# A change to a kernel

A Trainium2 kernel in Tile for eight cores. Each change is traced through the code before it is run; then its result is given, and at the end why.

## The inputs

From the reference program:

~~~python
kernel_name = 'mk_prb_d1_jaxref_r2_76ea37'
_drawn_inputs = setup_float32
def setup_float32(seed: int=0):
    np.random.seed(seed)
    _w = jnp.asarray
    def _L0_attn_setup():
        import jax, jax.numpy as jnp
        import numpy as np
        HEADS = 8
        KS = 4
        ST = 2
        key = jax.random.key(0)
        k1, k2, k3, k4 = jax.random.split(key, 4)
        B, L, C = (8, 1024, 512)
        s = C ** (-0.5)
        x = jax.random.normal(k1, (B, L, C), dtype=jnp.float32)
        w_qkv = jax.random.normal(k2, (C, 3 * C), dtype=jnp.float32) * s
        w_out = jax.random.normal(k3, (C, C), dtype=jnp.float32) * s
        b_out = jax.random.normal(k4, (C,), dtype=jnp.float32)
        return {'x': x, 'w_qkv': w_qkv, 'w_out': w_out, 'b_out': b_out}
    _L0_attn_in = _L0_attn_setup()
    def _L0_ffn_setup():
        import jax, jax.numpy as jnp
        import numpy as np
        BLOCK = 16
        _GRID = jnp.array([0.0, 0.5, 1.0, 1.5, 2.0, 3.0, 4.0, 6.0], dtype=jnp.float32)
        _MID = jnp.array([0.25, 0.75, 1.25, 1.75, 2.5, 3.5, 5.0], dtype=jnp.float32)
        def fp4_quant_dequant(x):
            shape = x.shape
            xb = x.reshape(shape[:-1] + (shape[-1] // BLOCK, BLOCK))
            scale = jnp.max(jnp.abs(xb), axis=-1, keepdims=True) / 6.0
            scale = jnp.maximum(scale, jnp.float32(1e-12))
            xn = xb / scale
            idx = jnp.searchsorted(_MID, jnp.abs(xn))
            q = _GRID[idx] * jnp.sign(xn) * scale
            return q.reshape(shape)
        def fp4_linear(x, w):
            xq = fp4_quant_dequant(x)
            wq = fp4_quant_dequant(w)
            return jnp.einsum('bsk,nk->bsn', xq, wq)
        key = jax.random.key(0)
        k1, k2, k3, k4 = jax.random.split(key, 4)
        H, I = (512, 1408)
        x = jax.random.normal(k1, (4, 2048, H), dtype=jnp.float32)
        w_gate = jax.random.normal(k2, (I, H), dtype=jnp.float32) * 0.02
        w_up = jax.random.normal(k3, (I, H), dtype=jnp.float32) * 0.02
        w_down = jax.random.normal(k4, (H, I), dtype=jnp.float32) * 0.02
        return {'x': x, 'w_gate': w_gate, 'w_up': w_up, 'w_down': w_down}
    _L0_ffn_in = _L0_ffn_setup()
    _d = {'L0_attn_x': _L0_attn_in['x'], 'L0_attn_w_qkv': _L0_attn_in['w_qkv'], 'L0_attn_w_out': _L0_attn_in['w_out'], 'L0_attn_b_out': _L0_attn_in['b_out'], 'L0_ffn_w_gate': _L0_ffn_in['w_gate'], 'L0_ffn_w_up': _L0_ffn_in['w_up'], 'L0_ffn_w_down': _L0_ffn_in['w_down']}
    _x0 = _d['L0_attn_x']
    _d['L0_attn_x'] = jax.random.normal(jax.random.fold_in(jax.random.key(0), 1), (8, 1024, 512), dtype=_x0.dtype)
    del _x0
    return _d
def setup_float32(seed=0):
    import zlib
    import numpy as np
    out = dict(_drawn_inputs(seed))
    spreads = {}
    factors = {}
    for name, (base, spread) in spreads.items():
        noise = np.random.default_rng([zlib.crc32(name.encode()), seed]).standard_normal(out[name].shape)
        drawn = base * np.exp(spread * noise) if base else spread * noise
        out[name] = jnp.asarray(drawn.astype(out[name].dtype))
    for name, factor in factors.items():
        out[name] = (out[name] * factor).astype(out[name].dtype)
    return out
def setup_inputs():
    return {k: jnp.asarray(v).astype(jnp.bfloat16) for k, v in setup_float32(0).items()}
~~~

## The kernel

This version passes the check below.

~~~python
import concourse.bass as bass
import concourse.tile as tile
from concourse import mybir
A = mybir.AluOpType
AF = mybir.ActivationFunctionType
AX = mybir.AxisListType
bf = mybir.dt.bfloat16
f32 = mybir.dt.float32
f16 = mybir.dt.float16
u16 = mybir.dt.uint16
_CORES = ("core_a", "core_b", "hbm")
SCALE = 512.0 ** -0.5
EPS = 1e-5
def input_shard_spec():
    return {
        "L0_attn_x": (_CORES, None, None),
        "L0_ffn_w_gate": (_CORES, None),
        "L0_ffn_w_up": (_CORES, None),
        "L0_ffn_w_down": (_CORES, None),
    }
def kernel(tc: tile.TileContext, ins: dict, outs: list) -> None:
    nc = tc.nc
    V, S, G, T = nc.vector, nc.scalar, nc.gpsimd, nc.tensor
    x = ins["L0_attn_x"].rearrange("b (t p) c -> p (b t) c", p=128)
    wqkv = ins["L0_attn_w_qkv"].rearrange("(k p) n -> p k n", p=128)
    wout = ins["L0_attn_w_out"].rearrange("(k p) n -> p k n", p=128)
    bout = ins["L0_attn_b_out"]
    wg, wu, wd = ins["L0_ffn_w_gate"], ins["L0_ffn_w_up"], ins["L0_ffn_w_down"]
    ov = outs[0].rearrange("b (t p) c -> p b t c", p=128)
    groups = [list(range(8))]
    with (
        tc.sbuf_pool(name="cst", bufs=1) as P,
        tc.sbuf_pool(name="wk", bufs=2) as WK,
        tc.psum_pool(name="ps", bufs=2) as PS,
    ):
        X = P.tile([128, 8, 512], bf, name="X")
        W = P.tile([128, 4, 1536], bf, name="W")
        WO = P.tile([128, 4, 512], bf, name="WO")
        WLQ = P.tile([128, 8192], bf, name="WLQ", tag="P64")
        WL, WQ = WLQ[:, 0:2240], WLQ[:, 2240:4480]
        y_w = WLQ[:, 4480:6720].bitcast(f16).rearrange("p (b e) -> p b e", e=16)
        bb = P.tile([128, 512], bf, name="bb")
        nc.sync.dma_start(out=X[:, 0, :], in_=x[:, 0, :])
        nc.sync.dma_start(out=WL[:, 0:512], in_=wg[0:128, :])
        nc.sync.dma_start(out=WL[0:48, 512:1024], in_=wg[128:176, :])
        nc.sync.dma_start(out=WL[48:128, 512:1024], in_=wu[0:80, :])
        nc.sync.dma_start(out=WL[0:96, 1024:1536], in_=wu[80:176, :])
        nc.sync.dma_start(out=WL[96:128, 1024:1536], in_=wu[0:32, :])
        nc.sync.dma_start(out=WL[0:64, 1536:2240], in_=wd[:, 0:704])
        nc.sync.dma_start(out=WL[64:128, 1536:2240], in_=wd[:, 704:1408])
        nc.sync.dma_start(out=X[:, 1, :], in_=x[:, 1, :])
        nc.sync.dma_start(out=W[:, :, 1024:1536], in_=wqkv[:, :, 1024:1536])
        for t in range(2, 8):
            nc.sync.dma_start(out=X[:, t, :], in_=x[:, t, :])
        nc.sync.dma_start(out=W[:, :, 0:1024], in_=wqkv[:, :, 0:1024])
        nc.sync.dma_start(out=bb[:], in_=bout[:].partition_broadcast(128))
        nc.sync.dma_start(out=WO[:], in_=wout)
        ident = P.tile([128, 128], bf, name="ident")
        G.memset(ident[:], 0.0)
        G.affine_select(out=ident[:], in_=ident[:], pattern=[[-1, 128]], compare_op=A.not_equal,
                        fill=1.0, base=0, channel_multiplier=1)
        eps = P.tile([128, 1], f32, name="eps")
        V.memset(eps[:], EPS)
        hot = P.tile([128, 32], f32, name="hot")
        G.memset(hot[:], 1.0)
        G.affine_select(out=hot[:], in_=hot[:], pattern=[[-4, 32]], compare_op=A.is_ge,
                        fill=0.0, base=0, channel_multiplier=1)
        G.affine_select(out=hot[:], in_=hot[:], pattern=[[4, 32]], compare_op=A.is_ge,
                        fill=0.0, base=3, channel_multiplier=-1)
        hot8 = P.tile([128, 8], f32, name="hot8")
        V.tensor_reduce(out=hot8[:], in_=hot[:].rearrange("p (c g) -> p g c", g=8), axis=AX.X, op=A.add)
        hot16 = P.tile([128, 16], f32, name="hot16")
        V.tensor_reduce(out=hot16[:], in_=hot[:].rearrange("p (c g) -> p g c", g=16), axis=AX.X, op=A.add)
        mneg = P.tile([128, 64, 8], bf, name="mneg")
        V.tensor_scalar(out=mneg[:], in0=hot8[:].unsqueeze(1).to_broadcast([128, 64, 8]),
                        scalar1=1.0, scalar2=1e30, op0=A.subtract, op1=A.mult)
        m01 = P.tile([128, 16, 4], bf, name="m01")
        V.tensor_copy(out=m01[:], in_=hot16[:].unsqueeze(2).to_broadcast([128, 16, 4]))
        r4 = P.tile([128, 4, 32], f32, name="r4")
        G.memset(r4[:], 0.0)
        G.affine_select(out=r4[:], in_=r4[:], pattern=[[-1, 4], [-4, 32]], compare_op=A.not_equal,
                        fill=1.0, base=0, channel_multiplier=1)
        res = P.tile([128, 4], f32, name="res")
        V.tensor_reduce(out=res[:], in_=r4[:], axis=AX.X, op=A.add)
        wide = P.tile([128, 136], bf, name="wide")
        G.memset(wide[:], 0.0)
        G.affine_select(out=wide[:], in_=wide[:], pattern=[[-1, 136]], compare_op=A.not_equal,
                        fill=1.0, base=4, channel_multiplier=1)
        sel = P.tile([128, 4, 136], bf, name="sel")
        for j in range(4):
            V.tensor_scalar(out=sel[:, j, :], in0=wide[:], scalar1=res[:, j:j + 1], scalar2=None, op0=A.mult)
        def quant(dst, src, nb, tag):
            am = WK.tile([128, nb], f32, name="am", tag="am" + tag, bufs=1 if tag == "w" else 2)
            V.tensor_reduce(out=am[:], in_=src.rearrange("p (b e) -> p b e", e=16), axis=AX.X,
                            op=A.max, apply_absolute_value=True)
            b1 = 1 if tag == "w" else 2
            ti = WK.tile([128, nb], f32, name="ti", tag="ti" + tag, bufs=b1)
            V.tensor_scalar(out=ti[:], in0=am[:], scalar1=2.0 ** 14 / 6.0, scalar2=2.0 ** 14 * 1e-12,
                            op0=A.mult, op1=A.max)
            iv = WK.tile([128, nb], f32, name="iv", tag="iv" + tag, bufs=b1)
            V.reciprocal(out=iv[:], in_=ti[:])
            y = y_w if tag == "w" else WK.tile([128, nb, 16], f16, name="y", tag="y" + tag, bufs=b1)
            V.tensor_tensor(out=y[:], in0=src.rearrange("p (b e) -> p b e", e=16),
                            in1=iv[:].unsqueeze(2).to_broadcast([128, nb, 16]), op=A.mult)
            yb = y[:].rearrange("p b e -> p (b e)").bitcast(u16)
            V.tensor_scalar(out=yb, in0=yb, scalar1=255, scalar2=None, op0=A.add)
            V.tensor_scalar(out=yb, in0=yb, scalar1=0xFE00, scalar2=None, op0=A.bitwise_and)
            G.tensor_tensor(out=dst.rearrange("p (b e) -> p b e", e=16), in0=y[:],
                            in1=ti[:].unsqueeze(2).to_broadcast([128, nb, 16]), op=A.mult)
        xnT = P.tile([128, 4, 1024], bf, name="xnT")
        xqT = P.tile([128, 4, 1024], bf, name="xqT")
        def layernorm(t):
            st = WK.tile([128, 6], f32, name="st")
            V.bn_stats(out=st[:], in_=X[:, t, :])
            mv = WK.tile([128, 2], f32, name="mv")
            V.bn_aggr(out=mv[:], in_=st[:])
            sd = WK.tile([128, 1], f32, name="sd")
            S.activation(out=sd[:], in_=mv[:, 1:2], func=AF.Sqrt, bias=eps[:], scale=1.0)
            rs = WK.tile([128, 1], f32, name="rs")
            V.reciprocal(out=rs[:], in_=sd[:])
            xn = WK.tile([128, 512], bf, name="xn", bufs=8)
            V.tensor_scalar(out=xn[:], in0=X[:, t, :], scalar1=mv[:, 0:1], scalar2=rs[:],
                            op0=A.subtract, op1=A.mult)
            tp = PS.tile([128, 8, 128], bf, name="tp")
            for k in range(4):
                T.transpose(tp[:, k, :], xn[:, 128 * k:128 * k + 128], ident[:])
            S.copy(out=xnT[:, :, 128 * t:128 * t + 128], in_=tp[:, 0:4, :])
            return xn
        def xquant(t, xn):
            xq = WK.tile([128, 512], bf, name="xq")
            quant(xq[:], xn[:], 32, "x")
            tp = PS.tile([128, 8, 128], bf, name="tp")
            for k in range(4):
                T.transpose(tp[:, k, :], xq[:, 128 * k:128 * k + 128], ident[:])
            S.copy(out=xqT[:, :, 128 * t:128 * t + 128], in_=tp[:, 0:4, :])
        xns = {0: layernorm(0)}
        quant(WQ, WL, 140, "w")
        GUs = P.tile([128, 4, 352], bf, name="GUs")
        WDs = P.tile([128, 11, 64], bf, name="WDs")
        GU = P.tile([128, 8, 4, 352], bf, name="GU")
        WD = P.tile([128, 8, 11, 64], bf, name="WD")
        for rt in range(3):
            n = 128 if rt < 2 else 96
            tp = PS.tile([128, 8, 128], bf, name="tp")
            for k in range(4):
                T.transpose(tp[:, k, :], WQ[:, 512 * rt + 128 * k:512 * rt + 128 * k + 128], ident[:])
            V.tensor_copy(out=GUs[:, :, 128 * rt:128 * rt + n], in_=tp[:, 0:4, 0:n])
        tp = PS.tile([128, 8, 128], bf, name="tp")
        for m in range(5):
            T.transpose(tp[:, m, :], WQ[:, 1536 + 128 * m:1664 + 128 * m], ident[:])
        for hh in range(2):
            T.transpose(tp[64 * hh:64 * hh + 64, 5, 0:64], WQ[64 * hh:64 * hh + 64, 2176:2240],
                        ident[64 * hh:64 * hh + 64, 64 * hh:64 * hh + 64])
        V.tensor_copy(out=WDs[:, 0:10, :].rearrange("p (h m) f -> p h m f", h=2),
                      in_=tp[:, 0:5, :].rearrange("p m (h f) -> p h m f", h=2))
        V.tensor_copy(out=WDs[:, 10, :], in_=tp[:, 5, 0:64])
        for dst, src, pat in ((GU, GUs, "R p k f -> S p R k f"), (WD, WDs, "R p k f -> S p R k f")):
            with tc.collective(replica_groups=groups, shared_outs=[dst[:]], sems=1) as cc:
                inc = cc.remote_dma_broadcast_einops(dst[:], src[:], remote_sem=cc.sems[0], repeat=pat)
                cc.wait_inc(cc.sems[0], inc, acquire=[dst[:]])
        xb = P.tile([128, 8, 512], f32, name="xb")
        cnt = P.tile([128, 3], f32, name="cnt")
        G.memset(cnt[:], 2.0)
        G.memset(cnt[0:2, 0:1], 1.0)
        G.affine_select(out=cnt[:, 2:3], in_=cnt[:, 2:3], pattern=[[0, 1]], compare_op=A.is_ge,
                        fill=1.0, base=125, channel_multiplier=-1)
        bc = P.tile([128, 3, 512], bf, name="bc")
        for c in range(3):
            G.tensor_scalar(out=bc[:, c, :], in0=bb[:], scalar1=cnt[:, c:c + 1], scalar2=1.0,
                            op0=A.mult, op1=A.mult)
        for t in range(8):
            c = 0 if t == 0 else 2 if t == 7 else 1
            G.tensor_tensor(out=xb[:, t, :], in0=X[:, t, :], in1=bc[:, c, :], op=A.add)
        QK = P.tile([128, 2, 4, 1032], bf, name="QK", tag="QK")
        VE = P.tile([128, 8, 512], bf, name="VE")
        VO = P.tile([128, 8, 512], bf, name="VO")
        G.memset(QK[:, :, :, 1024:1032], 0.0)
        G.memset(VO[96:128, 7, :], 0.0)
        for t in range(1, 8):
            xns[t] = layernorm(t)
        for u in range(4):
            pr = PS.tile([128, 2, 512], f32, name="pr")
            for a in range(2):
                t = 2 * u + a
                for k in range(4):
                    T.matmul(pr[:, a, :], lhsT=xnT[:, k, 128 * t:128 * t + 128], rhs=W[:, k, 1024:1536],
                             start=k == 0, stop=k == 3)
            S.copy(out=VE[:, 2 * u:2 * u + 2, :], in_=pr[:])
        nc.sync.dma_start(out=VO[0:126, :, :], in_=VE[2:128, :, :])
        nc.sync.dma_start(out=VO[126:128, 0:7, :], in_=VE[0:2, 1:8, :])
        for hf in range(2):
            for hp in range(4):
                pr = PS.tile([128, 2, 512], f32, name="pr")
                for a in range(2):
                    for k in range(4):
                        T.matmul(pr[:, a, :], lhsT=W[:, k, 512 * a + 128 * hp:512 * a + 128 * hp + 128],
                                 rhs=xnT[:, k, 512 * hf:512 * hf + 512], start=k == 0, stop=k == 3)
                S.copy(out=QK[:, :, hp, 512 * hf:512 * hf + 512], in_=pr[:])
        for t in range(8):
            xquant(t, xns[t])
        oT = P.tile([128, 4, 1024], bf, name="oT")
        P64 = P.tile([128, 2, 64, 16, 4], bf, name="P64", tag="P64")
        for hf in range(2):
            Sc = WK.tile([128, 64, 4], f32, name="Sc")
            for ps in range(2):
                pr = PS.tile([128, 2, 512], f32, name="pr")
                for hb in range(2):
                    T.matmul(pr[:, hb, :], lhsT=ident[:], rhs=mneg[:].rearrange("p a b -> p (a b)"),
                             start=True, stop=False, skip_group_check=True)
                for tl in range(4):
                    for hp in range(4):
                        for hb in range(2):
                            for b in range(4):
                                t0 = 512 * hf + 128 * tl + 32 * b + 2 * ps
                                c0 = (tl * 4 + hp) * 32
                                T.matmul(
                                    pr[32 * b:32 * b + 32, hb, c0:c0 + 32].rearrange("p (i g) -> p i g", i=4),
                                    lhsT=QK[64 * hb:64 * hb + 64, 0, hp, t0:t0 + 32],
                                    rhs=QK[64 * hb:64 * hb + 64, 1, hp, t0:t0 + 32].rearrange("p (g i) -> p i g", i=4),
                                    start=False, stop=True, skip_group_check=True)
                V.tensor_reduce(out=Sc[:, 32 * ps:32 * ps + 32, :].rearrange("p t i -> p (t i)"),
                                in_=pr[:].rearrange("p h (n g) -> p (h n) g", g=8), axis=AX.X, op=A.max)
            mx = WK.tile([128, 64], f32, name="mx")
            V.tensor_reduce(out=mx[:], in_=Sc[:], axis=AX.X, op=A.max)
            V.tensor_tensor(out=Sc[:], in0=Sc[:], in1=mx[:].unsqueeze(2).to_broadcast([128, 64, 4]), op=A.subtract)
            Ex = WK.tile([128, 64, 4], f32, name="Ex")
            S.activation(out=Ex[:], in_=Sc[:], func=AF.Exp, scale=SCALE)
            sm = WK.tile([128, 64], f32, name="sm")
            V.tensor_reduce(out=sm[:], in_=Ex[:], axis=AX.X, op=A.add)
            V.reciprocal(out=sm[:], in_=sm[:])
            Pc = WK.tile([128, 4, 64], bf, name="Pc")
            V.tensor_tensor(out=Pc[:].rearrange("p i t -> p t i"), in0=Ex[:],
                            in1=sm[:].unsqueeze(2).to_broadcast([128, 64, 4]), op=A.mult)
            pt = PS.tile([128, 512], f32, name="acc")
            ptv = pt[:, 0:256].rearrange("p (t j) -> p t j", j=4)
            for j in range(4):
                for i in range(4):
                    o = 4 - (i - j)
                    T.matmul(ptv[:, :, j], lhsT=sel[:, j, o:o + 128], rhs=Pc[:, i, :],
                             start=i == 0, stop=i == 3)
            PTb = WK.tile([128, 64, 4], bf, name="PTb")
            V.tensor_copy(out=PTb[:], in_=ptv)
            V.tensor_tensor(out=P64[:, hf, :, :, :],
                            in0=PTb[:].unsqueeze(2).to_broadcast([128, 64, 16, 4]),
                            in1=m01[:].unsqueeze(1).to_broadcast([128, 64, 16, 4]), op=A.mult)
        for ps in range(2):
            vt = VE if ps == 0 else VO
            for tp2 in range(4):
                pr = PS.tile([128, 2, 512], f32, name="pr")
                for tl2 in range(2):
                    t = 2 * tp2 + tl2
                    hf, tl = t // 4, t % 4
                    for hp in range(4):
                        for hb in range(2):
                            for r in range(2):
                                c0 = (tl2 * 4 + hp) * 64
                                ti = ((ps * 2 + hb) * 4 + tl) * 4 + hp
                                T.matmul(pr[64 * hb:64 * hb + 64, r, c0:c0 + 64],
                                         lhsT=vt[64 * r:64 * r + 64, t, 128 * hp + 64 * hb:128 * hp + 64 * hb + 64],
                                         rhs=P64[64 * r:64 * r + 64, hf, ti, :, :].rearrange("p g j -> p (g j)"),
                                         start=True, stop=True, skip_group_check=True)
                for tl2 in range(2):
                    t = 2 * tp2 + tl2
                    src = pr[:, :, 256 * tl2:256 * tl2 + 256].rearrange("p r (h q) -> p h r q", h=4)
                    if ps == 0:
                        S.copy(out=oT[:, :, 128 * t:128 * t + 128].rearrange("p h (r q) -> p h r q", r=2), in_=src)
                    elif t < 7:
                        d = oT[:, :, 128 * t + 2:128 * t + 130].rearrange("p h (r q) -> p h r q", r=2)
                        V.tensor_tensor(out=d, in0=src, in1=d, op=A.add)
                    else:
                        for r, n in ((0, 64), (1, 60)):
                            d = oT[:, :, 898 + 64 * r:898 + 64 * r + n]
                            V.tensor_tensor(out=d, in0=src[:, :, r, 0:n], in1=d, op=A.add)
        EV = P.tile([128, 2, 8, 512], bf, name="EV", tag="QK")
        for t in range(8):
            tok = slice(128 * t, 128 * t + 128)
            h = WK.tile([128, 1408], bf, name="h")
            for c in range(4):
                pr = PS.tile([128, 2, 512], f32, name="pr")
                for k in range(4):
                    for a in range(2):
                        T.matmul(pr[:, a, 0:352].rearrange("p (r f) -> p r f", r=2),
                                 lhsT=xqT[:, k, tok], rhs=GU[:, 2 * c:2 * c + 2, k, 176 * a:176 * a + 176],
                                 start=k == 0, stop=k == 3)
                s = WK.tile([128, 352], bf, name="s")
                S.activation(out=s[:], in_=pr[:, 0, 0:352], func=AF.Silu)
                V.tensor_tensor(out=h[:, 352 * c:352 * c + 352], in0=pr[:, 1, 0:352], in1=s[:], op=A.mult)
            hq = h
            quant(hq[:], h[:], 88, "h")
            hT = WK.tile([128, 11, 128], bf, name="hT")
            hq2 = hq[:].rearrange("p (h f) -> p h f", h=2)
            for part in (range(0, 6), range(6, 11)):
                tp = PS.tile([128, 8, 128], bf, name="tp")
                for n, ch in enumerate(part):
                    if ch < 10:
                        T.transpose(tp[:, n, :], hq2[:, ch // 5, 128 * (ch % 5):128 * (ch % 5) + 128], ident[:])
                    else:
                        for hh in range(2):
                            T.transpose(tp[64 * hh:64 * hh + 64, n, :], hq2[:, hh, 640:704], ident[:])
                if part[0] == 0:
                    V.tensor_copy(out=hT[:, 0:6, :], in_=tp[:, 0:6, :])
                else:
                    S.copy(out=hT[:, 6:11, :], in_=tp[:, 0:5, :])
            acc = PS.tile([128, 512], f32, name="acc")
            for hp in range(4):
                T.matmul(acc[:], lhsT=oT[:, hp, tok], rhs=WO[:, hp, :], start=hp == 0, stop=False)
            for ch in range(11):
                T.matmul(acc[:].rearrange("p (r f) -> p r f", r=8), lhsT=hT[:, ch, :], rhs=WD[:, :, ch, :],
                         start=False, stop=ch == 10)
            ot = WK.tile([128, 512], bf, name="ot")
            V.tensor_tensor(out=ot[:], in0=acc[:], in1=xb[:, t, :], op=A.add)
            ev = EV[:, t % 2, :, :]
            with tc.collective(replica_groups=groups, shared_outs=[ev], sems=1) as cc:
                inc = cc.remote_dma_broadcast_einops(ev, ot[:], remote_sem=cc.sems[0], repeat="R p f -> S p R f")
                cc.wait_inc(cc.sems[0], inc, acquire=[ev])
            nc.sync.dma_start(out=ov[:, :, t, :], in_=ev)
~~~

## The check

Each version is built for the chip and then run in the instruction-level simulator with its race detector on. The run must end, and the outputs must be finite and agree with the reference within bounds. A version can fail by a data race, a semaphore race, a deadlock, NaN or inf, wrong values, a read of memory that it has not written, or a refusal by the build. The simulator fills memory that was never written with NaN and refuses most reads of bytes that still belong to an earlier tile. Tile gives a tile its slot at its first write; tiles of one tag take their slots in the order in which the code first writes them, while other ready work may be reordered; a deadlock over slots is found when the kernel is built. The race detector takes semaphore waits and drains, with what follows from them, as order. Queue order serves between TensorE's matmuls and transposes, except in the row-tile case below; on another engine it does not order a compute instruction's write after an earlier compute instruction's read, whatever the distance. It also counts as data races, when nothing orders them, two engines on one PSUM bank and 32-partition quadrant, reads included; two matmuls from different row tiles of one tiling mode into one bank and quadrant; and two Pool instructions in which different Q7 cores both read or both write the same 16 partitions, the cores being counted from each operand's start partition. A wait on an engine's compute instruction covers its earlier compute instructions. Most reads of SBUF or PSUM bytes last written under another tensor's name are refused, padding included.

## Change 1, to the kernel above

~~~diff
--- before.py
+++ after.py
@@ -38,21 +38,21 @@
         WO = P.tile([128, 4, 512], bf, name="WO")
         WLQ = P.tile([128, 8192], bf, name="WLQ", tag="P64")
         WL, WQ = WLQ[:, 0:2240], WLQ[:, 2240:4480]
-        y_w = WLQ[:, 4480:6720].bitcast(f16).rearrange("p (b e) -> p b e", e=16)
+        y_w = WLQ[:, 4480:6720].bitcast(f16)
         bb = P.tile([128, 512], bf, name="bb")
-        nc.sync.dma_start(out=X[:, 0, :], in_=x[:, 0, :])
+        for t in range(3):
+            nc.sync.dma_start(out=X[:, t, :], in_=x[:, t, :])
+        nc.sync.dma_start(out=W[:, :, 1024:1536], in_=wqkv[:, :, 1024:1536])
+        for t in range(3, 8):
+            nc.sync.dma_start(out=X[:, t, :], in_=x[:, t, :])
         nc.sync.dma_start(out=WL[:, 0:512], in_=wg[0:128, :])
         nc.sync.dma_start(out=WL[0:48, 512:1024], in_=wg[128:176, :])
         nc.sync.dma_start(out=WL[48:128, 512:1024], in_=wu[0:80, :])
         nc.sync.dma_start(out=WL[0:96, 1024:1536], in_=wu[80:176, :])
         nc.sync.dma_start(out=WL[96:128, 1024:1536], in_=wu[0:32, :])
+        nc.sync.dma_start(out=W[:, :, 0:1024], in_=wqkv[:, :, 0:1024])
         nc.sync.dma_start(out=WL[0:64, 1536:2240], in_=wd[:, 0:704])
         nc.sync.dma_start(out=WL[64:128, 1536:2240], in_=wd[:, 704:1408])
-        nc.sync.dma_start(out=X[:, 1, :], in_=x[:, 1, :])
-        nc.sync.dma_start(out=W[:, :, 1024:1536], in_=wqkv[:, :, 1024:1536])
-        for t in range(2, 8):
-            nc.sync.dma_start(out=X[:, t, :], in_=x[:, t, :])
-        nc.sync.dma_start(out=W[:, :, 0:1024], in_=wqkv[:, :, 0:1024])
         nc.sync.dma_start(out=bb[:], in_=bout[:].partition_broadcast(128))
         nc.sync.dma_start(out=WO[:], in_=wout)
         ident = P.tile([128, 128], bf, name="ident")
@@ -89,96 +89,57 @@
         sel = P.tile([128, 4, 136], bf, name="sel")
         for j in range(4):
             V.tensor_scalar(out=sel[:, j, :], in0=wide[:], scalar1=res[:, j:j + 1], scalar2=None, op0=A.mult)
-        def quant(dst, src, nb, tag):
-            am = WK.tile([128, nb], f32, name="am", tag="am" + tag, bufs=1 if tag == "w" else 2)
+        def quant(dst, src, y, nb, tag):
+            b1 = 1 if tag == "w" else 2
+            am = WK.tile([128, nb], f32, name="am", tag="am" + tag, bufs=b1)
             V.tensor_reduce(out=am[:], in_=src.rearrange("p (b e) -> p b e", e=16), axis=AX.X,
                             op=A.max, apply_absolute_value=True)
-            b1 = 1 if tag == "w" else 2
             ti = WK.tile([128, nb], f32, name="ti", tag="ti" + tag, bufs=b1)
             V.tensor_scalar(out=ti[:], in0=am[:], scalar1=2.0 ** 14 / 6.0, scalar2=2.0 ** 14 * 1e-12,
                             op0=A.mult, op1=A.max)
             iv = WK.tile([128, nb], f32, name="iv", tag="iv" + tag, bufs=b1)
             V.reciprocal(out=iv[:], in_=ti[:])
-            y = y_w if tag == "w" else WK.tile([128, nb, 16], f16, name="y", tag="y" + tag, bufs=b1)
-            V.tensor_tensor(out=y[:], in0=src.rearrange("p (b e) -> p b e", e=16),
+            V.tensor_tensor(out=y.rearrange("p (b e) -> p b e", e=16), in0=src.rearrange("p (b e) -> p b e", e=16),
                             in1=iv[:].unsqueeze(2).to_broadcast([128, nb, 16]), op=A.mult)
-            yb = y[:].rearrange("p b e -> p (b e)").bitcast(u16)
+            yb = y.bitcast(u16)
             V.tensor_scalar(out=yb, in0=yb, scalar1=255, scalar2=None, op0=A.add)
             V.tensor_scalar(out=yb, in0=yb, scalar1=0xFE00, scalar2=None, op0=A.bitwise_and)
-            G.tensor_tensor(out=dst.rearrange("p (b e) -> p b e", e=16), in0=y[:],
+            G.tensor_tensor(out=dst.rearrange("p (b e) -> p b e", e=16), in0=y.rearrange("p (b e) -> p b e", e=16),
                             in1=ti[:].unsqueeze(2).to_broadcast([128, nb, 16]), op=A.mult)
         xnT = P.tile([128, 4, 1024], bf, name="xnT")
         xqT = P.tile([128, 4, 1024], bf, name="xqT")
-        def layernorm(t):
+        QK = P.tile([128, 2, 4, 1032], bf, name="QK", tag="QK")
+        VE = P.tile([128, 8, 512], bf, name="VE")
+        VO = P.tile([128, 8, 512], bf, name="VO")
+        G.memset(QK[:, :, :, 1024:1032], 0.0)
+        G.memset(VO[96:128, 7, :], 0.0)
+        GUs = P.tile([128, 4, 352], bf, name="GUs")
+        WDs = P.tile([128, 11, 64], bf, name="WDs")
+        GU = P.tile([128, 8, 4, 352], bf, name="GU")
+        WD = P.tile([128, 8, 11, 64], bf, name="WD")
+        oT = P.tile([128, 4, 1024], bf, name="oT")
+        xns, xqs, hs, mvs = {}, {}, {}, {}
+        def ln(t):
             st = WK.tile([128, 6], f32, name="st")
             V.bn_stats(out=st[:], in_=X[:, t, :])
             mv = WK.tile([128, 2], f32, name="mv")
             V.bn_aggr(out=mv[:], in_=st[:])
             sd = WK.tile([128, 1], f32, name="sd")
             S.activation(out=sd[:], in_=mv[:, 1:2], func=AF.Sqrt, bias=eps[:], scale=1.0)
+            mvs[t] = mv, sd
+        def ln2(t):
+            mv, sd = mvs[t]
             rs = WK.tile([128, 1], f32, name="rs")
             V.reciprocal(out=rs[:], in_=sd[:])
-            xn = WK.tile([128, 512], bf, name="xn", bufs=8)
-            V.tensor_scalar(out=xn[:], in0=X[:, t, :], scalar1=mv[:, 0:1], scalar2=rs[:],
+            xns[t] = WK.tile([128, 512], bf, name="xn", bufs=8)
+            V.tensor_scalar(out=xns[t][:], in0=X[:, t, :], scalar1=mv[:, 0:1], scalar2=rs[:],
                             op0=A.subtract, op1=A.mult)
+        def tx(src, dst, t):
             tp = PS.tile([128, 8, 128], bf, name="tp")
             for k in range(4):
-                T.transpose(tp[:, k, :], xn[:, 128 * k:128 * k + 128], ident[:])
-            S.copy(out=xnT[:, :, 128 * t:128 * t + 128], in_=tp[:, 0:4, :])
-            return xn
-        def xquant(t, xn):
-            xq = WK.tile([128, 512], bf, name="xq")
-            quant(xq[:], xn[:], 32, "x")
-            tp = PS.tile([128, 8, 128], bf, name="tp")
-            for k in range(4):
-                T.transpose(tp[:, k, :], xq[:, 128 * k:128 * k + 128], ident[:])
-            S.copy(out=xqT[:, :, 128 * t:128 * t + 128], in_=tp[:, 0:4, :])
-        xns = {0: layernorm(0)}
-        quant(WQ, WL, 140, "w")
-        GUs = P.tile([128, 4, 352], bf, name="GUs")
-        WDs = P.tile([128, 11, 64], bf, name="WDs")
-        GU = P.tile([128, 8, 4, 352], bf, name="GU")
-        WD = P.tile([128, 8, 11, 64], bf, name="WD")
-        for rt in range(3):
-            n = 128 if rt < 2 else 96
-            tp = PS.tile([128, 8, 128], bf, name="tp")
-            for k in range(4):
-                T.transpose(tp[:, k, :], WQ[:, 512 * rt + 128 * k:512 * rt + 128 * k + 128], ident[:])
-            V.tensor_copy(out=GUs[:, :, 128 * rt:128 * rt + n], in_=tp[:, 0:4, 0:n])
-        tp = PS.tile([128, 8, 128], bf, name="tp")
-        for m in range(5):
-            T.transpose(tp[:, m, :], WQ[:, 1536 + 128 * m:1664 + 128 * m], ident[:])
-        for hh in range(2):
-            T.transpose(tp[64 * hh:64 * hh + 64, 5, 0:64], WQ[64 * hh:64 * hh + 64, 2176:2240],
-                        ident[64 * hh:64 * hh + 64, 64 * hh:64 * hh + 64])
-        V.tensor_copy(out=WDs[:, 0:10, :].rearrange("p (h m) f -> p h m f", h=2),
-                      in_=tp[:, 0:5, :].rearrange("p m (h f) -> p h m f", h=2))
-        V.tensor_copy(out=WDs[:, 10, :], in_=tp[:, 5, 0:64])
-        for dst, src, pat in ((GU, GUs, "R p k f -> S p R k f"), (WD, WDs, "R p k f -> S p R k f")):
-            with tc.collective(replica_groups=groups, shared_outs=[dst[:]], sems=1) as cc:
-                inc = cc.remote_dma_broadcast_einops(dst[:], src[:], remote_sem=cc.sems[0], repeat=pat)
-                cc.wait_inc(cc.sems[0], inc, acquire=[dst[:]])
-        xb = P.tile([128, 8, 512], f32, name="xb")
-        cnt = P.tile([128, 3], f32, name="cnt")
-        G.memset(cnt[:], 2.0)
-        G.memset(cnt[0:2, 0:1], 1.0)
-        G.affine_select(out=cnt[:, 2:3], in_=cnt[:, 2:3], pattern=[[0, 1]], compare_op=A.is_ge,
-                        fill=1.0, base=125, channel_multiplier=-1)
-        bc = P.tile([128, 3, 512], bf, name="bc")
-        for c in range(3):
-            G.tensor_scalar(out=bc[:, c, :], in0=bb[:], scalar1=cnt[:, c:c + 1], scalar2=1.0,
-                            op0=A.mult, op1=A.mult)
-        for t in range(8):
-            c = 0 if t == 0 else 2 if t == 7 else 1
-            G.tensor_tensor(out=xb[:, t, :], in0=X[:, t, :], in1=bc[:, c, :], op=A.add)
-        QK = P.tile([128, 2, 4, 1032], bf, name="QK", tag="QK")
-        VE = P.tile([128, 8, 512], bf, name="VE")
-        VO = P.tile([128, 8, 512], bf, name="VO")
-        G.memset(QK[:, :, :, 1024:1032], 0.0)
-        G.memset(VO[96:128, 7, :], 0.0)
-        for t in range(1, 8):
-            xns[t] = layernorm(t)
-        for u in range(4):
+                T.transpose(tp[:, k, :], src[:, 128 * k:128 * k + 128], ident[:])
+            S.copy(out=dst[:, :, 128 * t:128 * t + 128], in_=tp[:, 0:4, :])
+        def vmm(u):
             pr = PS.tile([128, 2, 512], f32, name="pr")
             for a in range(2):
                 t = 2 * u + a
@@ -186,22 +147,56 @@
                     T.matmul(pr[:, a, :], lhsT=xnT[:, k, 128 * t:128 * t + 128], rhs=W[:, k, 1024:1536],
                              start=k == 0, stop=k == 3)
             S.copy(out=VE[:, 2 * u:2 * u + 2, :], in_=pr[:])
-        nc.sync.dma_start(out=VO[0:126, :, :], in_=VE[2:128, :, :])
-        nc.sync.dma_start(out=VO[126:128, 0:7, :], in_=VE[0:2, 1:8, :])
-        for hf in range(2):
-            for hp in range(4):
-                pr = PS.tile([128, 2, 512], f32, name="pr")
-                for a in range(2):
-                    for k in range(4):
-                        T.matmul(pr[:, a, :], lhsT=W[:, k, 512 * a + 128 * hp:512 * a + 128 * hp + 128],
-                                 rhs=xnT[:, k, 512 * hf:512 * hf + 512], start=k == 0, stop=k == 3)
-                S.copy(out=QK[:, :, hp, 512 * hf:512 * hf + 512], in_=pr[:])
-        for t in range(8):
-            xquant(t, xns[t])
-        oT = P.tile([128, 4, 1024], bf, name="oT")
-        P64 = P.tile([128, 2, 64, 16, 4], bf, name="P64", tag="P64")
-        for hf in range(2):
-            Sc = WK.tile([128, 64, 4], f32, name="Sc")
+        def qkmm(hf, hp):
+            pr = PS.tile([128, 2, 512], f32, name="pr")
+            for a in range(2):
+                for k in range(4):
+                    T.matmul(pr[:, a, :], lhsT=W[:, k, 512 * a + 128 * hp:512 * a + 128 * hp + 128],
+                             rhs=xnT[:, k, 512 * hf:512 * hf + 512], start=k == 0, stop=k == 3)
+            S.copy(out=QK[:, :, hp, 512 * hf:512 * hf + 512], in_=pr[:])
+        def gather(dst, src):
+            with tc.collective(replica_groups=groups, shared_outs=[dst], sems=1) as cc:
+                inc = cc.remote_dma_broadcast_einops(dst, src, remote_sem=cc.sems[0], repeat="R p k f -> S p R k f")
+                cc.wait_inc(cc.sems[0], inc, acquire=[dst])
+        def wt_gu():
+            for rt in range(3):
+                n = 128 if rt < 2 else 96
+                tp = PS.tile([128, 8, 128], bf, name="tp")
+                for k in range(4):
+                    T.transpose(tp[:, k, :], WQ[:, 512 * rt + 128 * k:512 * rt + 128 * k + 128], ident[:])
+                S.copy(out=GUs[:, :, 128 * rt:128 * rt + n], in_=tp[:, 0:4, 0:n])
+            gather(GU[:], GUs[:])
+        def wt_d():
+            tp = PS.tile([128, 8, 128], bf, name="tp")
+            for m in range(5):
+                T.transpose(tp[:, m, :], WQ[:, 1536 + 128 * m:1664 + 128 * m], ident[:])
+            for hh in range(2):
+                T.transpose(tp[64 * hh:64 * hh + 64, 5, 0:64], WQ[64 * hh:64 * hh + 64, 2176:2240],
+                            ident[64 * hh:64 * hh + 64, 64 * hh:64 * hh + 64])
+            S.copy(out=WDs[:, 0:10, :].rearrange("p (h m) f -> p h m f", h=2),
+                   in_=tp[:, 0:5, :].rearrange("p m (h f) -> p h m f", h=2))
+            S.copy(out=WDs[:, 10, :], in_=tp[:, 5, 0:64])
+            gather(WD[:], WDs[:])
+        def xquant(t):
+            xqs[t] = WK.tile([128, 512], bf, name="xq", bufs=3)
+            y = WK.tile([128, 512], f16, name="y", tag="yx", bufs=3)
+            quant(xqs[t][:], xns[t][:], y[:], 32, "x")
+        def xb_all():
+            cnt = P.tile([128, 3], f32, name="cnt")
+            G.memset(cnt[:], 2.0)
+            G.memset(cnt[0:2, 0:1], 1.0)
+            G.affine_select(out=cnt[:, 2:3], in_=cnt[:, 2:3], pattern=[[0, 1]], compare_op=A.is_ge,
+                            fill=1.0, base=125, channel_multiplier=-1)
+            bc = P.tile([128, 3, 512], bf, name="bc")
+            for c in range(3):
+                G.tensor_scalar(out=bc[:, c, :], in0=bb[:], scalar1=cnt[:, c:c + 1], scalar2=1.0,
+                                op0=A.mult, op1=A.mult)
+            for t in range(8):
+                c = 0 if t == 0 else 2 if t == 7 else 1
+                G.tensor_tensor(out=xb[:, t, :], in0=X[:, t, :], in1=bc[:, c, :], op=A.add)
+        Scs, Pcs = {}, {}
+        def scores(hf):
+            Scs[hf] = WK.tile([128, 64, 4], f32, name="Sc")
             for ps in range(2):
                 pr = PS.tile([128, 2, 512], f32, name="pr")
                 for hb in range(2):
@@ -218,19 +213,25 @@
                                     lhsT=QK[64 * hb:64 * hb + 64, 0, hp, t0:t0 + 32],
                                     rhs=QK[64 * hb:64 * hb + 64, 1, hp, t0:t0 + 32].rearrange("p (g i) -> p i g", i=4),
                                     start=False, stop=True, skip_group_check=True)
-                V.tensor_reduce(out=Sc[:, 32 * ps:32 * ps + 32, :].rearrange("p t i -> p (t i)"),
+                V.tensor_reduce(out=Scs[hf][:, 32 * ps:32 * ps + 32, :].rearrange("p t i -> p (t i)"),
                                 in_=pr[:].rearrange("p h (n g) -> p (h n) g", g=8), axis=AX.X, op=A.max)
+        def softmax(hf):
+            Sc = Scs[hf]
             mx = WK.tile([128, 64], f32, name="mx")
             V.tensor_reduce(out=mx[:], in_=Sc[:], axis=AX.X, op=A.max)
             V.tensor_tensor(out=Sc[:], in0=Sc[:], in1=mx[:].unsqueeze(2).to_broadcast([128, 64, 4]), op=A.subtract)
             Ex = WK.tile([128, 64, 4], f32, name="Ex")
             S.activation(out=Ex[:], in_=Sc[:], func=AF.Exp, scale=SCALE)
+            return Ex
+        def softmax2(hf, Ex):
             sm = WK.tile([128, 64], f32, name="sm")
             V.tensor_reduce(out=sm[:], in_=Ex[:], axis=AX.X, op=A.add)
             V.reciprocal(out=sm[:], in_=sm[:])
-            Pc = WK.tile([128, 4, 64], bf, name="Pc")
-            V.tensor_tensor(out=Pc[:].rearrange("p i t -> p t i"), in0=Ex[:],
+            Pcs[hf] = WK.tile([128, 4, 64], bf, name="Pc")
+            V.tensor_tensor(out=Pcs[hf][:].rearrange("p i t -> p t i"), in0=Ex[:],
                             in1=sm[:].unsqueeze(2).to_broadcast([128, 64, 4]), op=A.mult)
+        def expand(hf):
+            Pc = Pcs[hf]
             pt = PS.tile([128, 512], f32, name="acc")
             ptv = pt[:, 0:256].rearrange("p (t j) -> p t j", j=4)
             for j in range(4):
@@ -239,54 +240,56 @@
                     T.matmul(ptv[:, :, j], lhsT=sel[:, j, o:o + 128], rhs=Pc[:, i, :],
                              start=i == 0, stop=i == 3)
             PTb = WK.tile([128, 64, 4], bf, name="PTb")
-            V.tensor_copy(out=PTb[:], in_=ptv)
+            S.copy(out=PTb[:], in_=ptv)
             V.tensor_tensor(out=P64[:, hf, :, :, :],
                             in0=PTb[:].unsqueeze(2).to_broadcast([128, 64, 16, 4]),
                             in1=m01[:].unsqueeze(1).to_broadcast([128, 64, 16, 4]), op=A.mult)
-        for ps in range(2):
+        def av(ps, tp2):
             vt = VE if ps == 0 else VO
-            for tp2 in range(4):
-                pr = PS.tile([128, 2, 512], f32, name="pr")
-                for tl2 in range(2):
-                    t = 2 * tp2 + tl2
-                    hf, tl = t // 4, t % 4
-                    for hp in range(4):
-                        for hb in range(2):
-                            for r in range(2):
-                                c0 = (tl2 * 4 + hp) * 64
-                                ti = ((ps * 2 + hb) * 4 + tl) * 4 + hp
-                                T.matmul(pr[64 * hb:64 * hb + 64, r, c0:c0 + 64],
-                                         lhsT=vt[64 * r:64 * r + 64, t, 128 * hp + 64 * hb:128 * hp + 64 * hb + 64],
-                                         rhs=P64[64 * r:64 * r + 64, hf, ti, :, :].rearrange("p g j -> p (g j)"),
-                                         start=True, stop=True, skip_group_check=True)
-                for tl2 in range(2):
-                    t = 2 * tp2 + tl2
-                    src = pr[:, :, 256 * tl2:256 * tl2 + 256].rearrange("p r (h q) -> p h r q", h=4)
-                    if ps == 0:
-                        S.copy(out=oT[:, :, 128 * t:128 * t + 128].rearrange("p h (r q) -> p h r q", r=2), in_=src)
-                    elif t < 7:
-                        d = oT[:, :, 128 * t + 2:128 * t + 130].rearrange("p h (r q) -> p h r q", r=2)
-                        V.tensor_tensor(out=d, in0=src, in1=d, op=A.add)
-                    else:
-                        for r, n in ((0, 64), (1, 60)):
-                            d = oT[:, :, 898 + 64 * r:898 + 64 * r + n]
-                            V.tensor_tensor(out=d, in0=src[:, :, r, 0:n], in1=d, op=A.add)
-        EV = P.tile([128, 2, 8, 512], bf, name="EV", tag="QK")
-        for t in range(8):
+            pr = PS.tile([128, 2, 512], f32, name="pr")
+            for tl2 in range(2):
+                t = 2 * tp2 + tl2
+                hf, tl = t // 4, t % 4
+                for hp in range(4):
+                    for hb in range(2):
+                        for r in range(2):
+                            c0 = (tl2 * 4 + hp) * 64
+                            ti = ((ps * 2 + hb) * 4 + tl) * 4 + hp
+                            T.matmul(pr[64 * hb:64 * hb + 64, r, c0:c0 + 64],
+                                     lhsT=vt[64 * r:64 * r + 64, t, 128 * hp + 64 * hb:128 * hp + 64 * hb + 64],
+                                     rhs=P64[64 * r:64 * r + 64, hf, ti, :, :].rearrange("p g j -> p (g j)"),
+                                     start=True, stop=True, skip_group_check=True)
+            for tl2 in range(2):
+                t = 2 * tp2 + tl2
+                src = pr[:, :, 256 * tl2:256 * tl2 + 256].rearrange("p r (h q) -> p h r q", h=4)
+                if ps == 0:
+                    S.copy(out=oT[:, :, 128 * t:128 * t + 128].rearrange("p h (r q) -> p h r q", r=2), in_=src)
+                elif t < 7:
+                    d = oT[:, :, 128 * t + 2:128 * t + 130].rearrange("p h (r q) -> p h r q", r=2)
+                    V.tensor_tensor(out=d, in0=src, in1=d, op=A.add)
+                else:
+                    for r, n in ((0, 64), (1, 60)):
+                        d = oT[:, :, 898 + 64 * r:898 + 64 * r + n]
+                        V.tensor_tensor(out=d, in0=src[:, :, r, 0:n], in1=d, op=A.add)
+        def gu(t, c):
             tok = slice(128 * t, 128 * t + 128)
-            h = WK.tile([128, 1408], bf, name="h")
-            for c in range(4):
-                pr = PS.tile([128, 2, 512], f32, name="pr")
-                for k in range(4):
-                    for a in range(2):
-                        T.matmul(pr[:, a, 0:352].rearrange("p (r f) -> p r f", r=2),
-                                 lhsT=xqT[:, k, tok], rhs=GU[:, 2 * c:2 * c + 2, k, 176 * a:176 * a + 176],
-                                 start=k == 0, stop=k == 3)
-                s = WK.tile([128, 352], bf, name="s")
-                S.activation(out=s[:], in_=pr[:, 0, 0:352], func=AF.Silu)
-                V.tensor_tensor(out=h[:, 352 * c:352 * c + 352], in0=pr[:, 1, 0:352], in1=s[:], op=A.mult)
-            hq = h
-            quant(hq[:], h[:], 88, "h")
+            if c == 0:
+                hs[t] = WK.tile([128, 1408], bf, name="h", bufs=3)
+            pr = PS.tile([128, 2, 512], f32, name="pr")
+            for k in range(4):
+                for a in range(2):
+                    T.matmul(pr[:, a, 0:352].rearrange("p (r f) -> p r f", r=2),
+                             lhsT=xqT[:, k, tok], rhs=GU[:, 2 * c:2 * c + 2, k, 176 * a:176 * a + 176],
+                             start=k == 0, stop=k == 3)
+            s = WK.tile([128, 352], bf, name="s")
+            S.activation(out=s[:], in_=pr[:, 0, 0:352], func=AF.Silu)
+            V.tensor_tensor(out=hs[t][:, 352 * c:352 * c + 352], in0=pr[:, 1, 0:352], in1=s[:], op=A.mult)
+        def hquant(t):
+            y = WK.tile([128, 1408], f16, name="y", tag="yh")
+            quant(hs[t][:], hs[t][:], y[:], 88, "h")
+        def down(t):
+            tok = slice(128 * t, 128 * t + 128)
+            hq = hs[t]
             hT = WK.tile([128, 11, 128], bf, name="hT")
             hq2 = hq[:].rearrange("p (h f) -> p h f", h=2)
             for part in (range(0, 6), range(6, 11)):
@@ -297,20 +300,93 @@
                     else:
                         for hh in range(2):
                             T.transpose(tp[64 * hh:64 * hh + 64, n, :], hq2[:, hh, 640:704], ident[:])
-                if part[0] == 0:
-                    V.tensor_copy(out=hT[:, 0:6, :], in_=tp[:, 0:6, :])
-                else:
-                    S.copy(out=hT[:, 6:11, :], in_=tp[:, 0:5, :])
-            acc = PS.tile([128, 512], f32, name="acc")
-            for hp in range(4):
-                T.matmul(acc[:], lhsT=oT[:, hp, tok], rhs=WO[:, hp, :], start=hp == 0, stop=False)
-            for ch in range(11):
-                T.matmul(acc[:].rearrange("p (r f) -> p r f", r=8), lhsT=hT[:, ch, :], rhs=WD[:, :, ch, :],
-                         start=False, stop=ch == 10)
+                S.copy(out=hT[:, part[0]:part[-1] + 1, :], in_=tp[:, 0:len(part), :])
+            nh = 2 if t == 7 else 1
+            n = 512 // nh
             ot = WK.tile([128, 512], bf, name="ot")
-            V.tensor_tensor(out=ot[:], in0=acc[:], in1=xb[:, t, :], op=A.add)
-            ev = EV[:, t % 2, :, :]
-            with tc.collective(replica_groups=groups, shared_outs=[ev], sems=1) as cc:
-                inc = cc.remote_dma_broadcast_einops(ev, ot[:], remote_sem=cc.sems[0], repeat="R p f -> S p R f")
-                cc.wait_inc(cc.sems[0], inc, acquire=[ev])
-            nc.sync.dma_start(out=ov[:, :, t, :], in_=ev)
+            for q in range(nh):
+                cs = slice(n * q, n * q + n)
+                acc = PS.tile([128, 512], f32, name="acc")
+                for hp in range(4):
+                    T.matmul(acc[:, 0:n], lhsT=oT[:, hp, tok], rhs=WO[:, hp, cs], start=hp == 0, stop=False)
+                for ch in range(11):
+                    T.matmul(acc[:, 0:n].rearrange("p (r f) -> p r f", f=64), lhsT=hT[:, ch, :],
+                             rhs=WD[:, n // 64 * q:n // 64 * q + n // 64, ch, :], start=False, stop=ch == 10)
+                V.tensor_tensor(out=ot[:, cs], in0=acc[:, 0:n], in1=xb[:, t, cs], op=A.add)
+                ev = EV[:, t % 2, :, cs]
+                with tc.collective(replica_groups=groups, shared_outs=[ev], sems=1) as cc:
+                    inc = cc.remote_dma_broadcast_einops(ev, ot[:, cs], remote_sem=cc.sems[0],
+                                                         repeat="R p f -> S p R f")
+                    cc.wait_inc(cc.sems[0], inc, acquire=[ev])
+                nc.sync.dma_start(out=ov[:, :, t, cs], in_=ev)
+        E = mybir.EngineType
+        with tc.manual_schedule(engines={E.PE, E.Activation, E.DVE, E.Pool, E.SP}):
+            ln(0)
+            for t in range(8):
+                if t < 7:
+                    ln(t + 1)
+                ln2(t)
+                tx(xns[t], xnT, t)
+                if t == 3:
+                    vmm(0)
+                if t >= 5:
+                    vmm(t - 4)
+            nc.sync.dma_start(out=VO[0:126, :, :], in_=VE[2:128, :, :])
+            nc.sync.dma_start(out=VO[126:128, 0:7, :], in_=VE[0:2, 1:8, :])
+            qkmm(0, 0)
+            quant(WQ[:, 0:1536], WL[:, 0:1536], y_w[:, 0:1536], 96, "w")
+            qkmm(0, 1)
+            wt_gu()
+            quant(WQ[:, 1536:2240], WL[:, 1536:2240], y_w[:, 1536:2240], 44, "v")
+            xquant(0)
+            xquant(1)
+            qkmm(0, 2)
+            wt_d()
+            qkmm(0, 3)
+            tx(xqs[0], xqT, 0)
+            xquant(2)
+            qkmm(1, 0)
+            tx(xqs[1], xqT, 1)
+            xquant(3)
+            qkmm(1, 1)
+            qkmm(1, 2)
+            tx(xqs[2], xqT, 2)
+            qkmm(1, 3)
+            tx(xqs[3], xqT, 3)
+            xb = P.tile([128, 8, 512], f32, name="xb")
+            P64 = P.tile([128, 2, 64, 16, 4], bf, name="P64", tag="P64")
+            scores(0)
+            scores(1)
+            e0 = softmax(0)
+            e1 = softmax(1)
+            gu(0, 0)
+            softmax2(0, e0)
+            gu(0, 1)
+            softmax2(1, e1)
+            expand(0)
+            gu(0, 2)
+            expand(1)
+            gu(0, 3)
+            hquant(0)
+            for c in range(4):
+                gu(1, c)
+            av(0, 0)
+            for tp2 in range(1, 4):
+                av(0, tp2)
+                av(1, tp2 - 1)
+            av(1, 3)
+            hquant(1)
+            xquant(4)
+            tx(xqs[4], xqT, 4)
+            xb_all()
+            EV = P.tile([128, 2, 8, 512], bf, name="EV", tag="QK")
+            for t in range(2, 8):
+                for c in range(4):
+                    gu(t, c)
+                hquant(t)
+                if t < 5:
+                    xquant(t + 3)
+                    tx(xqs[t + 3], xqT, t + 3)
+                down(t - 2)
+            down(6)
+            down(7)
~~~

### Trace

1. The diff, in order.
 - `y_w` becomes a flat f16 view of WLQ[:, 4480:6720].
 - The input loads are reordered on the SP queue.
 - `quant` takes `y` as an argument; weights split into tags "w" (96 blocks) and "v" (44).
 - QK, VE, VO, GUs, WDs, GU, WD and oT are declared earlier, with their two memsets.
 - `layernorm` becomes `ln`/`ln2`/`tx`.
 - `xq` and `yx` get bufs=3, and `h` gets bufs=3.
 - Several V.tensor_copy evacuations become S.copy (GUs, WDs, PTb, hT).
 - The body becomes functions called in a new order under `tc.manual_schedule`, with xb, P64 and EV declared there.
 - `down(7)` splits into two 256-column halves, each with its own collective.

2. Loads. Each destination slice of the old list appears once in the new one: X 0..2 and 3..7, both W parts, the eight WL pieces, bb, WO. `WL[0:96, 1024:1536]` and `WL[96:128, 1024:1536]` together fill all 128 partitions, so quant reads no unwritten byte.

3. Does the split quant cover the same blocks? 1536/16 = 96 and 704/16 = 44, sum 140. The y_w slices 0:1536 and 1536:2240 match WL and WQ. `y.bitcast(u16)` stays 2-byte, so width is unchanged. wt_gu reads WQ up to 512*2+512 = 1536, the first part. wt_d reads 1536 to 2240, and is called after the second quant. Each read finds its bytes.

4. Do slots recycle in an order that a fixed program order can meet? For mv and sd (2 slots), trip t=0 issues ln(0), ln(1), ln2(0); trip 1 issues ln(2), which needs mv0, last read in ln2(0). Trip 6 issues ln(7), needing mv5, read in trip 5. xn has 8 slots for 8 tiles. xq3 takes the slot of xq0, whose reader tx(0) precedes xquant(3); xq4 takes xq1's slot, read by tx(1); the loop writes xq5 to xq7, each followed by its tx. h: gu(3,0) takes the slot of h0, last read by down(0) in trip t=2. gu(7,0) takes h4, read by down(4) in trip 6. yh has two slots, each drained by the Pool multiply of its hquant. Every release is by an instruction written earlier than the claim, so in-order queues give no cycle.

5. Shared tags. P64 reuses WLQ's slot; its first write is in expand(0), after wt_d, the last WLQ reader. EV reuses QK's slot; its first write is in down(0), while the last QK reads are in scores(1). These handovers need only waits on earlier work.

6. PSUM. tp is 8*128*2 = 2048 B, 2 banks over two slots; pr is 4 banks; acc is 2. The sum is 8, unchanged. In scores, row tile hb writes bank hb; in av, row tile r writes bank r. The two row tiles thus stay in separate banks. In wt_d the 64-row transposes write different partition halves. The S.copy replacements read PSUM and write SBUF bf16, legal for ScalarE; the Trainium skill's PSUM page bars narrow writes into PSUM, not reads from it. Two engines never share a bank of a new tile at once: each evacuation depends on the matmuls into the banks it reads, and each bank of a tile is read by one engine only (in `gu`, ScalarE reads bank 0 and VectorE bank 1).

7. Does the new phase order read before a write? vmm(0) at t=3 needs xnT tiles 0,1; vmm(1..3) at t=5,6,7 need 2,3 then 4,5 then 6,7, all transposed by then. qkmm(0,·) needs tokens 0..511. scores(0) at tl=3, b=3, ps=1 has t0 = 384+96+2 = 482 and reads to 514, in the second half; all qkmm(1,·) precede it. scores(1) reads to 1026, covered by the memset of 1024:1032. gu(0) follows tx(0), gu(1) follows tx(1), gu(2) and gu(3) follow tx(2) and tx(3), gu(4) follows tx(4), and gu(5) in trip 5 follows tx(5) from trip 2.

8. The interleaved av. av(1,0) adds into oT columns 2..258 and reads columns 256,257, written by av(0,1), issued before it. av(1,2) reaches 128*5+130 = 770, written by av(0,3). av(1,3) with t=7 covers 898..962 and 962..1022, inside av(0,3)'s range. The cross-engine add after the copy is a tracked dependency on oT.

9. VO. `G.memset(VO[96:128, 7, :], 0.0)` is now earlier; the DMA rewrites partitions 96..125 of slot 7 and leaves 126,127 zero. The overlapping writes are tracked within VO. As for Pool cores counted from the start partition, the memset at 96 uses cores 0 and 1 on partitions that a full-width memset of QK gives to cores 6 and 7. The two touch different tensors with no common byte, and the two memsets also stand next to each other in the passing code. A hazard between them would need overlapping bytes, and later writes to VO come from DMA, so the overlap does not arise.

10. down(7): nh=2, n=256. acc[:, 0:256] viewed as r=4, f=64; rhs WD[:, 4q:4q+4, ch, :] is [128,4,64], matching. For t<7, n=512, the slice is 0:8. EV[:, 1, :, cs] is [128,8,256], source ot[:, cs] is [128,256]. The second add writes ot columns 256..511 while the first half is being sent, disjoint. Each half has its own `cc.sems[0]`. Peers overwrite ev of t=5 only through the collective's shared_outs, which follows the t=5 store in program order.

11. Could the collectives jam the fixed order? Gather GU needs GUs, from S.copy after the transposes after the first quant multiply on Pool, all earlier. All eight cores run the same order, so a blocked wait_inc depends only on peers reaching the same point. No cycle appears.

12. Names. xb, P64 and EV are closures bound before xb_all, expand and down are called. bb and bc feed xb as before.

13. Space, bytes per partition with 32 B padding. Constant pool: X, W, WO 24576; P64 16384; bb 1024; small constants (ident to sel) 3584; xnT, xqT 16384; GUs, WDs 4224; GU, WD 33792; xb 16384; cnt, bc 3104; QK/EV 16512; VE, VO 16384; oT 8192. Sum 160544. Work pool: statistics 256; xn 8192; xq 3072; yx 3072; scales x 768, w 1152, v 1152, h 2112; h 8448; yh 5632; Sc, Ex 4096; mx, sm 1024; Pc, PTb 2048; s 1408; hT 5632; ot 2048. Sum 50112. The total is 210656, against about 208 KiB, the usable figure the Trainium skill's SBUF page gives: about 2,200 B remain. It fits, narrowly.

14. Weighing. No fault was found on any path. The riskiest new access is the oT add of av(1, tp2-1) across a tile boundary, closed by `av(0, tp2)` standing before it. The thin margin of space is the main remaining doubt. The forecast is a pass.

Verdict before the run: it passes the check (chance of passing: 80 in 100).

### Result

The version passed the check.

## Why change 1 passed

A near version read memory that it had not written, or went out of bounds:

~~~text
concourse.bass_interp.WorkerFailure: Worker process crashed during simulation: 1 (exit code 1), 2 (exit code 1), 3 (exit code 1), 4 (exit code 1), 5 (exit code 1), 6 (exit code 1), 7 (exit code 1), 8 (exit code 1)
Worker 1 raised RuntimeError: Attempt to read data for sbuf tensor oT_174 (id: 31) accessed memory that's partially uninitialized
(The other workers' errors are in this exception's `raised`, and on stderr.)
~~~

From that version to this one:

~~~diff
--- before.py
+++ after.py
@@ -371,7 +371,9 @@
             for c in range(4):
                 gu(1, c)
-            for tp2 in range(4):
+            av(0, 0)
+            for tp2 in range(1, 4):
                 av(0, tp2)
-                av(1, tp2)
+                av(1, tp2 - 1)
+            av(1, 3)
             hquant(1)
             xquant(4)
~~~

The message names `oT`, and the place to look is the ps = 1 add into it. For tp2 below 3, `av(1, tp2)` adds into `oT[:, :, 128 * t + 2:128 * t + 130]`, so the last column of its second tile, t = 2·tp2+1, is 256·tp2+257. `av(0, tp2)` writes only columns 256·tp2 to 256·tp2+255 by `S.copy`. The last two columns of the add, which it reads as `in1=d`, come from `av(0, tp2 + 1)`.

The near version ran `av(0, tp2)` and then `av(1, tp2)`. For tp2 = 0 that reads columns 256 and 257 before any write, which fits the message: `oT_174` "partially uninitialized". The message does not name the columns, so they are read from the code.

In this version `av(0, 0)` comes first. The loop then runs `av(0, tp2)` before `av(1, tp2 - 1)`, and `av(1, 3)` closes it. `av(1, 0)` finds columns 256 and 257 written by `av(0, 1)`, and `av(1, 2)` finds 768 and 769 written by `av(0, 3)`. `av(1, 3)` takes the t = 7 branch and stops before column 1022, inside the 1024 columns.

The passing kernel was safe because it ran all four ps = 0 trips before ps = 1. The deciding rule is the check's refusal of unwritten reads.

On a chip. No chip run of this version is shown, and a pass in the simulator leaves that open.

The trace in hindsight. The forecast was right. Step 8 decided it and step 14 named the access.

Step 2, "the eight WL pieces": there are seven WL loads, two from wg, three from wu and two from wd. Coverage is unaffected.

Step 4, "trip t=0 issues ln(0)": `ln(0)` stands before the loop, and trip 0 issues `ln(1)` and `ln2(0)`. The order of the slots is the same.

Step 11, "a blocked wait_inc": by default it executes nothing and holds no engine; this core's later accesses to the acquired buffers wait.

Step 13 recounts to 210656 bytes, about 2,200 below the usable space of about 208 KiB, and the build accepted it.

Step 9, "would need overlapping bytes": the check states that rule by the same 16 partitions, not by common bytes, so the step's argument does not clear the two memsets. Both also stand in the kernel that passed before. Step 4's freedom from cycles and step 10's trust in `shared_outs` for reuse of EV rested on assumed behaviour. The run shows no report there, for this program in the simulator only.

To carry over. When passes over one buffer are interleaved and one pass is shifted by a few columns, work out the last column each trip reads and check that the trip writing it is issued earlier.
